# Attention inner pipeline: PSUM banks 4 and 5 exchange the turned-back values and the context transpose, with the tensor engine's waits rewritten to match

A Trainium2 kernel in raw Bass, reviewed for correctness before it was run.

## The reference

~~~python
import numpy as np
import jax
import jax.numpy as jnp
def _softmax(x, axis=-1):
    return jax.nn.softmax(x, axis=axis)
def _gelu(x):
    return jax.nn.gelu(x, approximate=True)
def _silu(x):
    return jax.nn.silu(x)
def _sigmoid(x):
    return jax.nn.sigmoid(x)
def _layernorm(x, axis=-1, eps=1e-05):
    m = jnp.mean(x, axis=axis, keepdims=True)
    v = jnp.var(x, axis=axis, keepdims=True)
    return (x - m) / jnp.sqrt(v + eps)
def _scatter_add(tgt, idx, src, axis=0):
    return tgt.at[idx].add(src)
def _segment_sum(src, seg, n):
    return jax.ops.segment_sum(src, seg, n)
kernel_name = 'mk_flamingo_gated_d2_seqx_r8_8f7188'
def setup_inputs(seed: int=0):
    np.random.seed(seed)
    _w = jnp.asarray
    def _rec_inputs():
        import jax
        import jax.numpy as jnp
        _rk = jax.random.key(seed)
        x = 7.22e-05 + 1 * jax.random.normal(jax.random.fold_in(_rk, 1), (16, 128, 128), jnp.float32)
        _lenS = 128 - jax.random.randint(jax.random.fold_in(_rk, 7), (16,), 0, max(1, 128 // 4) + 1, jnp.int32)
        _lenS2 = 120 - jax.random.randint(jax.random.fold_in(_rk, 8), (16,), 0, max(1, 120 // 4) + 1, jnp.int32)
        _ctx_1024P = jax.random.normal(jax.random.fold_in(_rk, 11), (16, 16, 128), jnp.float32)
        _ctx_1024c = jax.random.dirichlet(jax.random.fold_in(_rk, 511), 0.3 * jnp.ones((16,), jnp.float32), (16, 120))
        _ctx_1024t = jnp.einsum('bsk,bkd->bsd', _ctx_1024c, _ctx_1024P)
        _ctx_1024t = _ctx_1024t * jax.lax.rsqrt(jnp.mean(jnp.square(_ctx_1024t)) + 1e-12) * 0.953939
        ctx_1024 = 4.13588e-05 + 0.999923 * (_ctx_1024t + 0.3 * jax.random.normal(jax.random.fold_in(_rk, 611), (16, 120, 128), jnp.float32))
        _validS = jnp.arange(128)[None, :] < _lenS[:, None]
        _validS2 = jnp.arange(120)[None, :] < _lenS2[:, None]
        _causal = jnp.tril(jnp.ones((128, 128), dtype=bool))
        mask_Bx1xSxS2_bk1 = jnp.broadcast_to(_validS2[:, None, None, :], (16, 1, 128, 120))
        _g = jax.random.normal(jax.random.fold_in(_rk, 9001), (2, 2), jnp.float32)
        _g = jnp.sign(_g) * jnp.maximum(jnp.abs(_g), 1.0) + (_g == 0) * 1.0
        g_xattn = _g[0]
        g_ffn = _g[1]
        return (x, ctx_1024, mask_Bx1xSxS2_bk1, g_xattn, g_ffn)
    x, ctx_1024, mask_Bx1xSxS2_bk1, g_xattn, g_ffn = _rec_inputs()
    def _L0_xattn_setup():
        import jax, jax.numpy as jnp
        import numpy as np
        B, S, D, H = (4, 256, 128, 16)
        HD = D // H
        key = jax.random.key(seed)
        ks = jax.random.split(key, 12)
        scale = 1.0 / np.sqrt(D)
        inp = {'queries': jax.random.normal(ks[0], (B, S, D), jnp.float32), 'keys': jax.random.normal(ks[1], (B, S, D), jnp.float32), 'values': jax.random.normal(ks[2], (B, S, D), jnp.float32), 'mask': jax.random.randint(ks[3], (B, 1, S, S), 0, 2).astype(bool), 'Wq': jax.random.normal(ks[4], (D, D), jnp.float32) * scale, 'bq': jnp.zeros((D,), jnp.float32), 'Wk': jax.random.normal(ks[5], (D, D), jnp.float32) * scale, 'bk': jnp.zeros((D,), jnp.float32), 'Wv': jax.random.normal(ks[6], (D, D), jnp.float32) * scale, 'bv': jnp.zeros((D,), jnp.float32), 'Wo': jax.random.normal(ks[7], (D, D), jnp.float32) * scale, 'bo': jnp.zeros((D,), jnp.float32)}
        return inp
    _L0_xattn_all = _L0_xattn_setup()
    _L0_xattn_in = {k: v for k, v in _L0_xattn_all.items() if k in ('Wq', 'bq', 'Wk', 'bk', 'Wv', 'bv', 'Wo', 'bo')}
    del _L0_xattn_all
    def _L0_ffn_setup():
        import jax, jax.numpy as jnp
        import numpy as np
        B, S, D, E, H, K = (4, 256, 128, 8, 64, 2)
        key = jax.random.key(seed)
        ks = jax.random.split(key, 11)
        sc = 0.02
        return {'x': jax.random.normal(ks[0], (B, S, D), dtype=jnp.float32), 'gate_W': jax.random.normal(ks[1], (D, E), dtype=jnp.float32) * sc, 'W1': jax.random.normal(ks[2], (E, D, H), dtype=jnp.float32) * sc, 'b1': jnp.zeros((E, H), dtype=jnp.float32), 'W2': jax.random.normal(ks[3], (E, H, D), dtype=jnp.float32) * sc, 'b2': jnp.zeros((E, D), dtype=jnp.float32), 'Ws1': jax.random.normal(ks[4], (D, H), dtype=jnp.float32) * sc, 'bs1': jnp.zeros((H,), dtype=jnp.float32), 'Ws2': jax.random.normal(ks[5], (H, D), dtype=jnp.float32) * sc, 'bs2': jnp.zeros((D,), dtype=jnp.float32), 'route_scale': jnp.ones((), dtype=jnp.float32)}
    _L0_ffn_all = _L0_ffn_setup()
    _L0_ffn_in = {k: v for k, v in _L0_ffn_all.items() if k in ('gate_W', 'W1', 'b1', 'W2', 'b2', 'Ws1', 'bs1', 'Ws2', 'bs2', 'route_scale')}
    del _L0_ffn_all
    def _L1_xattn_setup():
        import jax, jax.numpy as jnp
        import numpy as np
        MODEL_DIM = 128
        HEADS = 16
        HEAD_DIM = MODEL_DIM // HEADS
        OUT_DIM = 128
        B, S = (2, 256)
        def _split_heads(x):
            b, s, _ = x.shape
            return x.reshape(b, s, HEADS, HEAD_DIM).transpose(0, 2, 1, 3)
        key = jax.random.key(seed)
        ks = jax.random.split(key, 10)
        scale = 1.0 / np.sqrt(MODEL_DIM)
        return {'query': jax.random.normal(ks[0], (B, S, MODEL_DIM), dtype=jnp.float32), 'bank': jax.random.normal(ks[1], (B, S, MODEL_DIM), dtype=jnp.float32), 'Wq': jax.random.normal(ks[2], (MODEL_DIM, MODEL_DIM), dtype=jnp.float32) * scale, 'bq': jnp.zeros((MODEL_DIM,), dtype=jnp.float32), 'Wk': jax.random.normal(ks[3], (MODEL_DIM, MODEL_DIM), dtype=jnp.float32) * scale, 'bk': jnp.zeros((MODEL_DIM,), dtype=jnp.float32), 'Wv': jax.random.normal(ks[4], (MODEL_DIM, MODEL_DIM), dtype=jnp.float32) * scale, 'bv': jnp.zeros((MODEL_DIM,), dtype=jnp.float32), 'Wo': jax.random.normal(ks[5], (OUT_DIM, MODEL_DIM), dtype=jnp.float32) * scale, 'bo': jnp.zeros((OUT_DIM,), dtype=jnp.float32)}
    _L1_xattn_all = _L1_xattn_setup()
    _L1_xattn_in = {k: v for k, v in _L1_xattn_all.items() if k in ('Wq', 'bq', 'Wk', 'bk', 'Wv', 'bv', 'Wo', 'bo')}
    del _L1_xattn_all
    def _L1_ffn_setup():
        import jax, jax.numpy as jnp
        import numpy as np
        DIM = 128
        def _reference_tuple_inner(x, W_r, W_k, W_v, mu_r, mu_k):
            B, T, C = x.shape
            x_prev = jnp.concatenate([jnp.zeros((B, 1, C), x.dtype), x[:, :-1, :]], axis=1)
            xr = mu_r * x + (1.0 - mu_r) * x_prev
            xk = mu_k * x + (1.0 - mu_k) * x_prev
            r = jax.nn.sigmoid(jnp.einsum('btc,dc->btd', xr, W_r))
            k = jnp.einsum('btc,dc->btd', xk, W_k)
            k_act = jnp.square(jax.nn.relu(k))
            out = r * jnp.einsum('btc,dc->btd', k_act, W_v)
            new_state = x[:, -1, :]
            return (out, new_state)
        key = jax.random.key(seed)
        ks = jax.random.split(key, 6)
        B, T, C = (8, 256, DIM)
        x = jax.random.normal(ks[0], (B, T, C), dtype=jnp.float32)
        s = 1.0 / np.sqrt(C)
        W_r = jax.random.uniform(ks[1], (C, C), jnp.float32, -s, s)
        W_k = jax.random.uniform(ks[2], (C, C), jnp.float32, -s, s)
        W_v = jax.random.uniform(ks[3], (C, C), jnp.float32, -s, s)
        mu_r = jax.random.uniform(ks[4], (C,), jnp.float32)
        mu_k = jax.random.uniform(ks[5], (C,), jnp.float32)
        return {'x': x, 'W_r': W_r, 'W_k': W_k, 'W_v': W_v, 'mu_r': mu_r, 'mu_k': mu_k}
    _L1_ffn_all = _L1_ffn_setup()
    _L1_ffn_in = {k: v for k, v in _L1_ffn_all.items() if k in ('W_r', 'W_k', 'W_v', 'mu_r', 'mu_k')}
    del _L1_ffn_all
    return {'x': x, 'ctx_1024': ctx_1024, 'mask_Bx1xSxS2_bk1': mask_Bx1xSxS2_bk1, 'g_xattn': g_xattn, 'g_ffn': g_ffn, 'L0_xattn_Wq': _L0_xattn_in['Wq'], 'L0_xattn_bq': _L0_xattn_in['bq'], 'L0_xattn_Wk': _L0_xattn_in['Wk'], 'L0_xattn_bk': _L0_xattn_in['bk'], 'L0_xattn_Wv': _L0_xattn_in['Wv'], 'L0_xattn_bv': _L0_xattn_in['bv'], 'L0_xattn_Wo': _L0_xattn_in['Wo'], 'L0_xattn_bo': _L0_xattn_in['bo'], 'L0_ffn_gate_W': _L0_ffn_in['gate_W'], 'L0_ffn_W1': _L0_ffn_in['W1'], 'L0_ffn_b1': _L0_ffn_in['b1'], 'L0_ffn_W2': _L0_ffn_in['W2'], 'L0_ffn_b2': _L0_ffn_in['b2'], 'L0_ffn_Ws1': _L0_ffn_in['Ws1'], 'L0_ffn_bs1': _L0_ffn_in['bs1'], 'L0_ffn_Ws2': _L0_ffn_in['Ws2'], 'L0_ffn_bs2': _L0_ffn_in['bs2'], 'L0_ffn_route_scale': _L0_ffn_in['route_scale'], 'L1_xattn_Wq': _L1_xattn_in['Wq'], 'L1_xattn_bq': _L1_xattn_in['bq'], 'L1_xattn_Wk': _L1_xattn_in['Wk'], 'L1_xattn_bk': _L1_xattn_in['bk'], 'L1_xattn_Wv': _L1_xattn_in['Wv'], 'L1_xattn_bv': _L1_xattn_in['bv'], 'L1_xattn_Wo': _L1_xattn_in['Wo'], 'L1_xattn_bo': _L1_xattn_in['bo'], 'L1_ffn_W_r': _L1_ffn_in['W_r'], 'L1_ffn_W_k': _L1_ffn_in['W_k'], 'L1_ffn_W_v': _L1_ffn_in['W_v'], 'L1_ffn_mu_r': _L1_ffn_in['mu_r'], 'L1_ffn_mu_k': _L1_ffn_in['mu_k']}
def reference(x, ctx_1024, mask_Bx1xSxS2_bk1, g_xattn, g_ffn, L0_xattn_Wq, L0_xattn_bq, L0_xattn_Wk, L0_xattn_bk, L0_xattn_Wv, L0_xattn_bv, L0_xattn_Wo, L0_xattn_bo, L0_ffn_gate_W, L0_ffn_W1, L0_ffn_b1, L0_ffn_W2, L0_ffn_b2, L0_ffn_Ws1, L0_ffn_bs1, L0_ffn_Ws2, L0_ffn_bs2, L0_ffn_route_scale, L1_xattn_Wq, L1_xattn_bq, L1_xattn_Wk, L1_xattn_bk, L1_xattn_Wv, L1_xattn_bv, L1_xattn_Wo, L1_xattn_bo, L1_ffn_W_r, L1_ffn_W_k, L1_ffn_W_v, L1_ffn_mu_r, L1_ffn_mu_k):
    import jax
    import jax.numpy as jnp
    def _L0_xattn_ref(queries, keys, values, mask, Wq, bq, Wk, bk, Wv, bv, Wo, bo):
        import jax, jax.numpy as jnp
        import numpy as np
        B, S, D, H = (4, 256, 128, 16)
        HD = D // H
        b, sq, d = queries.shape
        def split_heads(x):
            return x.reshape(b, x.shape[1], H, HD).transpose(0, 2, 1, 3)
        q = split_heads(queries @ Wq + bq)
        k = split_heads(keys @ Wk + bk)
        v = split_heads(values @ Wv + bv)
        scores = jnp.einsum('bhqd,bhkd->bhqk', q, k) / jnp.sqrt(jnp.float32(HD))
        scores = jnp.where(mask, jnp.float32(-1000000000000000.0), scores)
        attn = jax.nn.softmax(scores, axis=-1)
        ctx = jnp.einsum('bhqk,bhkd->bhqd', attn, v)
        ctx = ctx.transpose(0, 2, 1, 3).reshape(b, sq, d)
        return ctx @ Wo + bo
    def _L0_ffn_ref(x, gate_W, W1, b1, W2, b2, Ws1, bs1, Ws2, bs2, route_scale):
        import jax, jax.numpy as jnp
        import numpy as np
        B, S, D, E, H, K = (4, 256, 128, 8, 64, 2)
        scores = jax.nn.sigmoid(x @ gate_W) * route_scale
        topk_scores, topk_idx = jax.lax.top_k(scores, K)
        topk_w = topk_scores / topk_scores.sum(-1, keepdims=True)
        onehot = jax.nn.one_hot(topk_idx, E, dtype=x.dtype)
        gate_full = jnp.einsum('bsk,bske->bse', topk_w, onehot)
        h = jax.nn.gelu(jnp.einsum('bsd,edh->bseh', x, W1) + b1, approximate=False)
        y = jnp.einsum('bseh,ehd->bsed', h, W2) + b2
        expert_out = jnp.einsum('bse,bsed->bsd', gate_full, y)
        shared = jax.nn.gelu(x @ Ws1 + bs1, approximate=False) @ Ws2 + bs2
        return expert_out + shared
    def _L1_xattn_ref(query, bank, Wq, bq, Wk, bk, Wv, bv, Wo, bo):
        import jax, jax.numpy as jnp
        import numpy as np
        MODEL_DIM = 128
        HEADS = 16
        HEAD_DIM = MODEL_DIM // HEADS
        OUT_DIM = 128
        B, S = (2, 256)
        def _split_heads(x):
            b, s, _ = x.shape
            return x.reshape(b, s, HEADS, HEAD_DIM).transpose(0, 2, 1, 3)
        q = _split_heads(query @ Wq.T + bq)
        k = _split_heads(bank @ Wk.T + bk)
        v = _split_heads(bank @ Wv.T + bv)
        score_scale = jnp.sqrt(jnp.float32(HEAD_DIM))
        scores = jnp.einsum('bhqd,bhkd->bhqk', q / score_scale, k)
        attn = jax.nn.softmax(scores, axis=-1)
        ctx = jnp.einsum('bhqk,bhkd->bhqd', attn, v)
        b, h, sq, hd = ctx.shape
        ctx = ctx.transpose(0, 2, 1, 3).reshape(b, sq, MODEL_DIM)
        return ctx @ Wo.T + bo
    def _L1_ffn_ref(x, W_r, W_k, W_v, mu_r, mu_k):
        import jax, jax.numpy as jnp
        import numpy as np
        DIM = 128
        def _reference_tuple_inner(x, W_r, W_k, W_v, mu_r, mu_k):
            B, T, C = x.shape
            x_prev = jnp.concatenate([jnp.zeros((B, 1, C), x.dtype), x[:, :-1, :]], axis=1)
            xr = mu_r * x + (1.0 - mu_r) * x_prev
            xk = mu_k * x + (1.0 - mu_k) * x_prev
            r = jax.nn.sigmoid(jnp.einsum('btc,dc->btd', xr, W_r))
            k = jnp.einsum('btc,dc->btd', xk, W_k)
            k_act = jnp.square(jax.nn.relu(k))
            out = r * jnp.einsum('btc,dc->btd', k_act, W_v)
            new_state = x[:, -1, :]
            return (out, new_state)
        return _reference_tuple_inner(x, W_r, W_k, W_v, mu_r, mu_k)[0]
    x = x + jnp.tanh(g_xattn[0]) * _L0_xattn_ref(_layernorm(x, axis=-1), ctx_1024, ctx_1024, mask_Bx1xSxS2_bk1, L0_xattn_Wq, L0_xattn_bq, L0_xattn_Wk, L0_xattn_bk, L0_xattn_Wv, L0_xattn_bv, L0_xattn_Wo, L0_xattn_bo)
    x = x + jnp.tanh(g_ffn[0]) * _L0_ffn_ref(_layernorm(x, axis=-1), L0_ffn_gate_W, L0_ffn_W1, L0_ffn_b1, L0_ffn_W2, L0_ffn_b2, L0_ffn_Ws1, L0_ffn_bs1, L0_ffn_Ws2, L0_ffn_bs2, L0_ffn_route_scale)
    x = x + jnp.tanh(g_xattn[1]) * _L1_xattn_ref(_layernorm(x, axis=-1), ctx_1024, L1_xattn_Wq, L1_xattn_bq, L1_xattn_Wk, L1_xattn_bk, L1_xattn_Wv, L1_xattn_bv, L1_xattn_Wo, L1_xattn_bo)
    x = x + jnp.tanh(g_ffn[1]) * _L1_ffn_ref(_layernorm(x, axis=-1), L1_ffn_W_r, L1_ffn_W_k, L1_ffn_W_v, L1_ffn_mu_r, L1_ffn_mu_k)
    return x
_drawn_inputs = setup_inputs
def setup_inputs(seed=0):
    import zlib
    import numpy as np
    out = dict(_drawn_inputs(seed))
    spreads = {'g_ffn': (-1.0, 0.6),
     'L0_xattn_bq': (0.0, 0.365),
     'L0_xattn_bk': (0.0, 0.8),
     'L0_xattn_bv': (0.0, 0.1),
     'L0_xattn_bo': (0.0, 0.1),
     'L0_ffn_b1': (0.0, 0.8),
     'L0_ffn_b2': (0.0, 0.1),
     'L0_ffn_bs1': (0.0, 0.8),
     'L0_ffn_bs2': (0.0, 0.1),
     'L1_xattn_bq': (0.0, 0.441),
     'L1_xattn_bk': (0.0, 0.8),
     'L1_xattn_bv': (0.0, 0.1),
     'L1_xattn_bo': (0.0, 0.1)}
    factors = {'L0_ffn_W1': 6.899,
     'L0_ffn_W2': 6.217,
     'L0_ffn_Ws1': 4.812,
     'L0_ffn_Ws2': 4.361,
     'L1_ffn_W_r': 3.769,
     'L1_ffn_mu_r': 8.0}
    for name, (base, spread) in spreads.items():
        noise = np.random.default_rng([zlib.crc32(name.encode()), seed]).standard_normal(out[name].shape)
        drawn = base * np.exp(spread * noise) if base else spread * noise
        out[name] = jnp.asarray(drawn.astype(out[name].dtype))
    for name, factor in factors.items():
        out[name] = (out[name] * factor).astype(out[name].dtype)
    return out
~~~

## The kernel before

This version passed the check below.

Parts that the change does not touch are left out, as marked.

~~~python
import concourse.bass as bass
from concourse import mybir
from contextlib import ExitStack
F32 = mybir.dt.float32
BF16 = mybir.dt.bfloat16
U8 = mybir.dt.uint8
ALU = mybir.AluOpType
ACT = mybir.ActivationFunctionType
AX = mybir.AxisListType
B, S, SK, D = 16, 128, 120, 128
H, HD = 16, 8
E, HID = 8, 64
PARTS = 3
STACK = PARTS * PARTS * HD
ROWS = STACK + PARTS
VW, CW = 32, 16
NG, GB = 4, 4
GT, GK = GB * S, GB * SK
UNITS, UH = 4, 4
LAYERS = 2
MASKED = -float(2 ** 50)
EPS = 1e-5
SCALE = float(HD) ** -0.5
K_STEPS, Q_STEPS, V_STEP, TURN_STEP = (2, 3, 4), (6, 7, 8), 10, 0
LAG = 10
NBLK = E * HID // 128
MASK_K = (1, 3,)
def gated_blocks(nc, x, ctxT, mask, wts, w2sh, bcols, brows, gates, ident, identh, negidh, sel, rank, onesrows, out):
    ctx = ExitStack()
    with ctx:
        def sb(name, shape, dt=F32):
            return ctx.enter_context(nc.sbuf_tensor(name, shape, dt))
        def sem(name):
            return ctx.enter_context(nc.semaphore(name))
        X = sb("X", [S, B, D])
        CT = sb("CT", [D, B * SK])
        WT = sb("WT", [128, 21 * 128])
        W2S = sb("W2S", [HID + E + 1, 128])
        BC = sb("BC", [128, 13])
        BR = sb("BR", [128, LAYERS, 128])
        GA = sb("GA", [128, 5])
        TG = sb("TG", [128, 4])
        IDF = sb("IDF", [128, 128])
        IDH = sb("IDH", [128, 128], BF16)
        NEG = sb("NEG", [128, 128], BF16)
        SEL = sb("SEL", [128, NBLK * 128], BF16)
        RANK = sb("RANK", [128, B, E])
        MU8 = sb("MU8", [S, B, SK], U8)
        MB = sb("MB", [S, B, SK], BF16)
        MT = sb("MT", [SK, B, S], BF16)
# ... lines 51 to 62 left out
        QS = [sb(f"QS{i}", [ROWS, 2, H, GT // 2], BF16) for i in range(2)]
        KS = [sb(f"KS{i}", [ROWS, 2, H, GK // 2], BF16) for i in range(2)]
        VS = [sb(f"VS{i}", [SK, GB, H // 2, 6 * HD]) for i in range(3)]
# ... lines 66 to 69 left out
        P = [sb(f"P{i}", [SK, H, S]) for i in range(2)]
        cx = [sb(f"cx{i}", [128, 2 * S]) for i in range(2)]
        rec = sb("rec", [S, H])
        cn = [sb(f"cn{i}", [S, D]) for i in range(2)]
        cT = [sb(f"cT{i}", [D, S]) for i in range(2)]
        XT4 = sb("XT4", [D, NG, GT])
        FF = sb("FF", [128, 10, GT])
# ... lines 77 to 102 left out
        bank = [ctx.enter_context(nc.psum_tensor(f"bank{i}", [128, 512], F32)) for i in range(8)]
        qparts = nc.dram_tensor("qparts", [2, 2, PARTS, HD, H, GT // 2], BF16).ap()
        kparts = nc.dram_tensor("kparts", [2, 2, PARTS, HD, H, GK // 2], BF16).ap()
        def W(i, n=128):
            return WT[:, i * 128:i * 128 + n]
        WQ, WK, WV, WO = [0, 4], [1, 5], [2, 6], [3, 7]
        W1, WSH, WGATE, W2, WR, WKK, WVV = 8, 12, 13, 14, 18, 19, 20
# ... lines 110 to 122 left out
        qm_done = sem("qm_done"); max_done = sem("max_done"); nm_ok = sem("nm_ok")
        nt_done = sem("nt_done"); nt_evac = sem("nt_evac"); m_ld = [sem("m_ld0"), sem("m_ld1")]; m_last = sem("m_last")
        km_done = sem("km_done"); exp_done = sem("exp_done")
        pv_done = sem("pv_done"); cx_ok = sem("cx_ok"); cb_done = sem("cb_done"); cn_ok = sem("cn_ok"); ct_done = sem("ct_done"); ct_evac = sem("ct_evac")
        op_done = sem("op_done"); xa_ok = sem("xa_ok")
        lg_done = sem("lg_done"); lg_evac = sem("lg_evac"); g_ok = sem("g_ok"); gt_done = sem("gt_done"); gt_evac = sem("gt_evac"); gp_evac = sem("gp_evac")
        h_done = sem("h_done"); h_act = sem("h_act"); gb_done = sem("gb_done"); hs_ok = sem("hs_ok")
        y_done = sem("y_done"); xf_ok = sem("xf_ok")
        xd_ok = sem("xd_ok"); xr_ok = sem("xr_ok"); xk_ok = sem("xk_ok")
        r_done = sem("r_done"); r_act = sem("r_act"); kk_done = sem("kk_done"); kr_ok = sem("kr_ok"); ks_ok = sem("ks_ok")
        vv_done = sem("vv_done"); y_ok = sem("y_ok"); xo_ok = sem("xo_ok"); xo_last = sem("xo_last"); wv_ok = sem("wv_ok"); o_out = sem("o_out")
        block = ctx.enter_context(nc.Block())
        def bseq(Bi):
            return Bi % B, Bi // GB, Bi % GB
        NB = LAYERS * B
        KVB = bank[6]
        QB = bank[7]
        QS_BANK = [bank[0], bank[1], bank[7]]
        def norm_at(L, s):
            G, p = prep_at(L, s + 1)
            if s >= 0 and p == 0 and G != L * NG + 1 and G != NG:
                return 2 * L, G % NG
            g = ffn_norm_at(s)
            return (2 * L + 1, g) if g is not None and s < B else None
        FILL = B + 1
        def prep_at(L, s):
            g, p = divmod(s + 5, GB)
            G = L * NG + g
            return (G, p) if g <= NG and G < LAYERS * NG else (None, None)
        def ffn_norm_at(s):
            g, r = divmod(s - 10, GB)
            return g if s >= 10 and r == 0 and g < NG - 1 else None
        def ffn_turn_at(s):
            return NG - 2 if s == B + 3 else ffn_norm_at(s) if s < B else None
        CHUNKS = [(0, 4), (4, 8), (8, 12), (12, 15), (15, 16)]
        LAST = len(CHUNKS) - 1
        def q_bank(G):
            return QB if G % NG == 0 else KVB
        def turn_bank(phase, g):
            if phase in (0, 2):
                return q_bank(g)
            return KVB if phase == 3 or g < NG - 1 else QB
        def out_bank(Bi):
            return bank[5] if Bi >= B + 10 else KVB
        LN_ORDER = [(0, 0), (0, 1), (0, 2), (0, 3), (1, 0), (1, 1), (1, 2), (1, 3),
                    (2, 0), (2, 1), (2, 2), (2, 3), (3, 0), (3, 1), (3, 2), (3, 3), (3, 4)]
        def ln_no(phase, g):
            return LN_ORDER.index((phase, g))
        def filled_k(U):
            return UNITS <= U < B * UNITS and U % UNITS in MASK_K
        def fills_k(U):
            return sum(filled_k(i) for i in range(U))
        @block.sync
        def _(sp):
            def x_load(g):
                sp.dma_start(X[:, GB * g:GB * g + GB, :], x[GB * g:GB * g + GB, :, :].rearrange("b s d -> s b d")).then_inc(x_in[g], 16)
            x_load(0)
            sp.dma_start(IDF[:, :], ident).then_inc(w_in, 16)
            sp.dma_start(WT[:, 0:2 * 128], wts[:, 0:2 * 128]).then_inc(w_in, 16)
            sp.dma_start(CT[:, 0:GK], ctxT[:, 0:GK]).then_inc(c_in, 16)
            sp.dma_start(BC[:, :], bcols).then_inc(w_in, 16)
            sp.dma_start(NEG[:, :], negidh).then_inc(w_in, 16)
            sp.dma_start(CT[:, GK:], ctxT[:, GK:]).then_inc(c_in2, 16)
            def later_loads(i):
                if i == 0:
                    sp.dma_start(WT[:, 4 * 128:W1 * 128], wts[:, 4 * 128:W1 * 128]).then_inc(w_in3, 16)
                    x_load(2)
                    x_load(3)
                if i == 1:
                    sp.dma_start(WT[:, W1 * 128:W2 * 128], wts[:, W1 * 128:W2 * 128]).then_inc(w_in2, 16)
                if i == 2:
                    sp.dma_start(WT[:, W2 * 128:], wts[:, W2 * 128:]).then_inc(w_in2, 16)
                if i == 3:
                    sp.wait_ge(pool_c, 13)
                    sp.dma_start(W2S[:, :], w2sh).then_inc(w_in2, 16)
                    sp.dma_start(SEL[0:PARTS * E, :], sel).then_inc(w_in2, 16)
                    sp.dma_start(RANK[:, :, :], rank).then_inc(w_in2, 16)
            def k_store(G):
                sp.wait_ge(k_evac, PARTS * (G + 1))
                if G >= 2:
                    for f in range(2):
                        sp.wait_ge(k_ld[G % 2][f], 16 * PARTS * (G // 2))
# ... lines 205 to 237 left out
            for L in range(LAYERS):
# ... lines 239 to 257 left out
                if L == 0:
                    q_store(NG)
                    q_load(NG, 0)
                    q_load(NG, 1)
            sp.wait_ge(nt_evac, NB)
            for p in range(1, PARTS):
                sp.dma_start(QS[1][STACK + p:STACK + p + 1, 1, :, S:2 * S], nmT[1][p * H:(p + 1) * H, :]).then_inc(m_last, 16)
# ... lines 265 to 272 left out
        def _(po):
# ... lines 274 to 301 left out
            def max_rows(Bi):
                b, G, k = bseq(Bi)
                po.wait_ge(nt_evac, Bi + 1)
                if G >= 2 and k % 2 == 0:
                    po.wait_ge(km_done, (GB * (G - 2) + k + 2) * UNITS)
                for p in range(PARTS if Bi < NB - 1 else 1):
                    po.dma_start(QS[G % 2][STACK + p:STACK + p + 1, k // 2, :, (k % 2) * S:(k % 2 + 1) * S],
                                 nmT[Bi % 2][p * H:(p + 1) * H, :]).then_inc(m_ld[Bi % 2], 16)
# ... lines 310 to 317 left out
            for L in range(LAYERS):
# ... lines 319 to 333 left out
                else:
                    x_difference(1)
                    max_rows(NB - 1)
                    ln_rstd_(ln_no(3, 2))
                    x_difference(2)
# ... lines 339 to 346 left out
        def _(v):
            n_chain = [0]
            def mark(ins):
                n_chain[0] += 1
                ins.then_inc(dve_c, 1)
                return n_chain[0]
            def link(ins):
                v.wait_ge(dve_c, mark(ins))
# ... lines 355 to 382 left out
                        v.wait_ge(xt_done, n)
                for k in (i, i + 1):
                    ins = nc.vector.tensor_scalar(xn[:, k, :], X[:, GB * g + k, :], mv[:, k, 0:1], rstd[:, k:k + 1],
                                                  ALU.subtract, ALU.mult)
                if i + 2 == GB:
                    ins.then_inc(xn_ok, 1)
            def ln(phase, g):
                ln_statistics(phase, g, 0)
                ln_statistics(phase, g, 2)
                ln_aggregate(phase, g)
            def ln_apply(phase, g):
                ln_normalise(phase, g, 0)
                ln_normalise(phase, g, 2)
            def row_max(Bi, r):
                U = Bi * UNITS + r
                v.wait_ge(qm_done, U + 1)
                if r == 0 and Bi >= 2:
                    v.wait_ge(nm_ok, Bi - 1)
                ins = nc.vector.tensor_reduce(nmx[Bi % 2][:, UH * r:UH * r + UH],
                                              QS_BANK[U % 3][:, 0:UH * SK].rearrange("p (h k) -> p h k", k=SK),
                                              AX.X, ALU.max, negate=True)
                ins.then_inc(max_done, 1)
            def parts_and_normalise(Bi, Bn):
                a = Bi is not None
                c = Bn is not None
                if a:
                    i = Bi % 2
                    v.wait_ge(max_done, UNITS * (Bi + 1))
                    if Bi >= 1:
                        v.wait_ge(nm_ok, Bi)
                    if Bi >= 2:
                        v.wait_ge(nt_done, Bi - 1)
                    first = mark(nc.vector.tensor_copy(nmp[i][:, 0, :], nmx[i][:, :]))
                if c:
                    v.wait_ge(cb_done, Bn + 1)
                    if Bn >= 1:
                        v.wait_ge(cn_ok, Bn)
                    if Bn >= 2:
                        v.wait_ge(ct_done, Bn - 1)
                    pv = bank[4][:, 2 * S:4 * S].rearrange("p (h c) -> p h c", c=CW)
                if a:
                    v.wait_ge(dve_c, first)
                    second = mark(nc.vector.tensor_tensor(nmr[:, :], nmx[i][:, :], nmp[i][:, 0, :], ALU.subtract))
                if c:
                    total = mark(nc.vector.reciprocal(rec[:, :], pv[:, :, HD]))
                if a:
                    v.wait_ge(dve_c, second)
                    third = mark(nc.vector.tensor_copy(nmp[i][:, 1, :], nmr[:, :]))
                if c:
                    v.wait_ge(dve_c, total)
                    nc.vector.tensor_tensor(cn[Bn % 2][:, :].rearrange("p (h d) -> p h d", d=HD), pv[:, :, 0:HD],
                                            rec[:, :].unsqueeze(2).broadcast_to([S, H, HD]), ALU.mult).then_inc(cn_ok, 1)
                if a:
                    v.wait_ge(dve_c, third)
                    nc.vector.tensor_tensor(nmp[i][:, 2, :], nmr[:, :], nmp[i][:, 1, :], ALU.subtract).then_inc(nm_ok, 1)
            def add_attention(Bi):
                b, G, k = bseq(Bi)
                v.wait_ge(op_done, Bi + 1)
                if k == 0:
                    v.wait_ge(xb_ok, G + 1)
                nc.vector.scalar_tensor_tensor(X[:, b, :], out_bank(Bi)[:, 0:128], TG[:, 2 * (Bi // B):2 * (Bi // B) + 1],
                                               X[:, b, :], ALU.mult, ALU.add).then_inc(xa_ok, 1)
            def bias_row(L):
                v.wait_ge(bo_done, LAYERS)
                v.wait_ge(w_in1, 64)
                v.wait_ge(tg_ok, 1)
                link(nc.vector.tensor_tensor(tgbo[:, L, :], bank[4][:, 128 * L:128 * L + 128], BR[:, L, :], ALU.add))
                nc.vector.tensor_scalar(tgbo[:, L, :], tgbo[:, L, :], TG[:, 2 * L:2 * L + 1], None, ALU.mult).then_inc(bo_ok, 1)
            def last_k(G):
                v.wait_ge(k_done, PARTS * (G + 1))
                L = G // NG
                nc.vector.tensor_scalar(kp[:, PARTS - 1, :], KVB[:, 0:GK], BC[:, 2 * L + 1:2 * L + 2], None, ALU.add).then_inc(k_evac, 1)
            def last_q(G):
                v.wait_ge(q_done, PARTS * (G + 1))
                L = G // NG
                nc.vector.tensor_scalar(qp[:, PARTS - 1, :], q_bank(G)[:, :], BC[:, 2 * L:2 * L + 1], None, ALU.add).then_inc(q_evac, 1)
            ln(0, 0)
            ln_apply(0, 0)
            v.wait_ge(w_in, 64)
# ... lines 462 to 477 left out
            def wide(x, lo, hi):
                return x[:, lo:hi].unsqueeze(2).broadcast_to([S, hi - lo, E])
            def best(src, m, oh, lo, hi):
                e = eq[:, lo:hi, :]
# ... lines 482 to 693 left out
        def _(a):
# ... lines 695 to 715 left out
            def xt_copy(phase, g):
# ... lines 717 to 719 left out
                if phase == 1:
                    nc.scalar.activation(XT4[:, g, :], src, ACT.Copy).then_inc(xt_evac, 1)
                elif phase == 3:
                    lo, hi = CHUNKS[g]
                    nc.scalar.activation(xsh[:, lo:hi, 1:S + 1], src[:, 0:(hi - lo) * S].rearrange("p (b s) -> p b s", s=S), ACT.Copy).then_inc(xt_evac, 1)
                else:
                    nc.scalar.activation(xnT[:, :], src, ACT.Copy).then_inc(xt_evac, 1)
            def q_part(G, p):
                a.wait_ge(q_done, PARTS * G + p + 1)
                if G >= 1 and p == 0:
                    a.wait_ge(q_st, 16 * PARTS * G)
                L = G // NG
                nc.scalar.activation(qp[:, p, :], q_bank(G)[:, :], ACT.Identity, bias=BC[:, 2 * L:2 * L + 1]).then_inc(q_evac, 1)
            def k_part(G, p):
# ... lines 734 to 736 left out
                L = G // NG
                nc.scalar.activation(kp[:, p, :], KVB[:, 0:GK], ACT.Identity, bias=BC[:, 2 * L + 1:2 * L + 2]).then_inc(k_evac, 1)
            def v_copy(G):
                a.wait_ge(v_done, G + 1)
                if G >= 3:
                    a.wait_ge(pv_done, GB * (G - 2))
                nc.scalar.activation(VS[G % 3][:, :, :, :].rearrange("p b h (c d) -> p (b h) c d", d=HD)[:, :, 0:5:4, :],
                                     KVB[0:SK, :].rearrange("p (m c d) -> p m c d", c=2, d=HD), ACT.Copy).then_inc(v_evac, 1)
            def mask_copy(i):
                a.wait_ge(mt_done, i + 1)
                half = B // 2
                nc.scalar.activation(MT[:, half * i:half * i + half, :],
                                     bank[2 + i][:, :].bitcast(BF16)[0:SK, :].rearrange("p (b s) -> p b s", s=S), ACT.Copy).then_inc(mt_ok, 1)
            def fill_k(U):
                a.wait_ge(exp_done, U - 1)
                nc.scalar.activation(bank[2 + U % 2][0:SK, :].rearrange("p (h s) -> p h s", s=S),
                                     MT[:, U // UNITS, :].unsqueeze(1).broadcast_to([SK, UH, S]), ACT.Copy).then_inc(km_fill, 1)
            def nt_copy(Bi):
                a.wait_ge(nt_done, Bi + 1)
                if Bi >= 2:
                    a.wait_ge(m_ld[Bi % 2], 48 * (Bi // 2))
                nc.scalar.activation(nmT[Bi % 2][:, :], bank[5][:, :].bitcast(BF16)[0:PARTS * H, 0:S], ACT.Copy).then_inc(nt_evac, 1)
            def exps(Bi, r):
                U = Bi * UNITS + r
                a.wait_ge(km_done, U + 1)
                if r == 0 and Bi >= 2:
                    a.wait_ge(pv_done, Bi - 1)
                hh = slice(UH * r, UH * r + UH)
                src = bank[2 + U % 2][0:SK, :].rearrange("p (h s) -> p h s", s=S)
                nc.scalar.activation(P[Bi % 2][:, hh, :], src, ACT.Exp, scale=SCALE).then_inc(exp_done, 1)
            def cx_copy(Bi):
                a.wait_ge(pv_done, Bi + 1)
                if Bi >= 2:
                    a.wait_ge(cb_done, Bi - 1)
                nc.scalar.activation(cx[Bi % 2][:, :], bank[4][:, 0:2 * S], ACT.Copy).then_inc(cx_ok, 1)
            def ct_copy(Bi):
                a.wait_ge(ct_done, Bi + 1)
                if Bi >= 2:
                    a.wait_ge(op_done, Bi - 1)
                nc.scalar.activation(cT[Bi % 2][:, :], bank[5][:, 0:128], ACT.Copy).then_inc(ct_evac, 1)
            def prep(G, u):
                for p in range(PARTS):
                    if u == K_STEPS[p] + 1 and G != NG + 1:
                        k_part(G, p)
                    if u == Q_STEPS[p] + 1 and G != NG:
                        q_part(G, p)
                if u == V_STEP + 1:
                    v_copy(G)
                if u == TURN_STEP + 1 and G != NG:
                    xt_copy(2 * (G // NG), G % NG)
            k_part(0, 0)
            xt_copy(0, 0)
            k_part(0, 1)
            for p in range(PARTS - 1):
                q_part(0, p)
            first_q_store()
            v_copy(0)
            a.wait_ge(w_in1, 64)
            nc.scalar.activation(TG[:, :], GA[:, 0:4], ACT.Tanh).then_inc(tg_ok, 1)
            first_q_load(0)
            first_q_load(1)
            def logit_exp(g):
                a.wait_ge(lg_done, g + 1)
                nc.scalar.activation(sc[:, GB * g:GB * g + GB, :], KVB[:, 0:GB * E].rearrange("p (b e) -> p b e", e=E),
                                     ACT.Exp, scale=-1.0).then_inc(lg_evac, 1)
            def last_logit_exps():
                a.wait_ge(lg_done, NG)
                nc.scalar.activation(sc[:, B // 2:B, :], QB[:, 0:2 * GB * E].rearrange("p (b e) -> p b e", e=E),
                                     ACT.Exp, scale=-1.0).then_inc(lg_evac, 2)
            def gt_copy(g):
                a.wait_ge(gt_done, g + 1)
                nc.scalar.activation(gpT[0:PARTS * E, :], bank[5][:, :].bitcast(BF16)[0:PARTS * E, 512:1024], ACT.Copy).then_inc(gp_evac, 1)
                if g >= 2:
                    a.wait_ge(y_done, g - 1)
                nc.scalar.activation(h5[g % 2][HID:HID + E + 1, :], bank[6][HID:HID + E + 1, :], ACT.Copy).then_inc(gt_evac, 1)
            def gelu(g, k):
                j = g * (NBLK + 1) + k
                a.wait_ge(h_done, j + 1)
                if k < NBLK:
# ... lines 816 to 836 left out
            def last_drain():
# ... lines 838 to 842 left out
                cx_copy(B + 12)
                nt_copy(NB - 1)
                e(56)
                k_relu(0)
# ... lines 847 to 873 left out
            for L in range(LAYERS):
                for u in range(UNITS):
                    prep(L * NG + 1, u)
                for s in range(B + 6 if L == 0 else B):
                    G, p = prep_at(L, s)
                    for r in range(UNITS):
# ... lines 880 to 892 left out
                        U = UNITS * s + r - LAG
# ... lines 894 to 929 left out
                else:
                    last_drain()
        @block.tensor
        def _(pe):
            mm = nc.tensor.matmul
            kv_reader = [None]
            q_reader = [None]
# ... lines 937 to 948 left out
            def turn(phase, g):
# ... lines 950 to 954 left out
                for i in range(CHUNKS[g][1] - CHUNKS[g][0] if phase == 3 else GB):
                    last = nc.tensor.transpose(o[:, i * S:(i + 1) * S], xn[:, i, :], IDF[:, :])
                last.then_inc(xt_done, 1)
                reader[0] = (xt_evac, n + 1)
            def q_proj(G, p):
# ... lines 960 to 969 left out
            def v_proj(G):
                L, g = G // NG, G % NG
                bank_read(kv_reader)
                for i in range(GB):
                    c = (g * GB + i) * SK
                    last = mm(KVB[0:SK, i * D:(i + 1) * D], CT[:, c:c + SK], W(WV[L]), start=True, stop=True)
                last.then_inc(v_done, 1)
                kv_reader[0] = (v_evac, G + 1)
            def bias_product(L):
                mm(bank[4][:, 128 * L:128 * L + 128], BC[:, 11 + L:12 + L].broadcast_to([128, 128]), W(WO[L]), start=True, stop=True).then_inc(bo_done, 1)
            def scores_q(Bi, r):
                b, G, k = bseq(Bi)
                U = Bi * UNITS + r
# ... lines 983 to 991 left out
                       MB[:, b, :].unsqueeze(1).broadcast_to([S, UH, SK]), start=True, stop=False, skip_group_check=True)
                for j in range(UH):
                    h = UH * r + j
                    last = mm(o[:, j * SK:(j + 1) * SK], QS[G % 2][0:STACK, k // 2, h, (k % 2) * S:(k % 2 + 1) * S],
                              KS[G % 2][0:STACK, k // 2, h, (k % 2) * SK:(k % 2 + 1) * SK], start=not masked, stop=True, skip_group_check=True)
                last.then_inc(qm_done, 1)
            def scores_k(Bi, r):
                b, G, k = bseq(Bi)
                U = Bi * UNITS + r
                o = bank[2 + U % 2]
                if filled_k(U):
                    pe.wait_ge(km_fill, fills_k(U + 1))
                elif U >= 2:
                    pe.wait_ge(exp_done, U - 1)
                else:
                    pe.wait_ge(mt_ok, U + 1)
                if r == 0 and Bi < NB - 1:
                    pe.wait_ge(m_ld[Bi % 2], 48 * (Bi // 2 + 1))
                elif r == 0:
                    pe.wait_ge(m_ld[Bi % 2], 48 * (Bi // 2) + 16)
                    pe.wait_ge(m_last, 32)
                masked = Bi < B and not filled_k(U)
                if masked:
                    mm(o[0:SK, :].rearrange("p (h s) -> p h s", s=S), MB[:, b, :],
                       IDH[:, :].unsqueeze(1).broadcast_to([S, UH, S]), start=True, stop=False, skip_group_check=True)
                for j in range(UH):
                    h = UH * r + j
                    last = mm(o[0:SK, j * S:(j + 1) * S], KS[G % 2][0:ROWS, k // 2, h, (k % 2) * SK:(k % 2 + 1) * SK],
                              QS[G % 2][0:ROWS, k // 2, h, (k % 2) * S:(k % 2 + 1) * S], start=not masked and not filled_k(U), stop=True, skip_group_check=True)
                last.then_inc(km_done, 1)
            def turn_mask(i):
                half = B // 2
                for b in range(half):
                    last = nc.tensor.transpose(bank[2 + i][:, :].bitcast(BF16)[0:SK, b * S:b * S + S], MB[:, half * i + b, :], IDH[:, :])
                last.then_inc(mt_done, 1)
            def turn_max(Bi):
                pe.wait_ge(nm_ok, Bi + 1)
                if Bi >= 1:
                    pe.wait_ge(nt_evac, Bi)
                if Bi % B >= 5:
                    pe.wait_ge(ct_evac, Bi - 4)
                elif Bi >= B:
                    pe.wait_ge(ct_evac, B)
                    pe.wait_ge(gt_evac, NG)
                nc.tensor.transpose(bank[5][:, :].bitcast(BF16)[0:PARTS * H, 0:S],
                                    nmp[Bi % 2][:, :, :].rearrange("p c h -> p (c h)"), IDH[:, :]).then_inc(nt_done, 1)
            def values(Bi):
                b, G, k = bseq(Bi)
                pe.wait_ge(exp_done, UNITS * (Bi + 1))
                if Bi >= 1:
                    pe.wait_ge(cn_ok, Bi)
                else:
                    pe.wait_ge(bo_ok, LAYERS)
                if Bi == B:
                    pe.wait_ge(xf_ok, NG)
                if k == 0:
                    pe.wait_ge(v_evac, G + 1)
                for i in range(2):
                    for c in range(2):
                        for j in range(4):
                            h = 8 * i + 2 * j + c
                            last = mm(bank[4][VW * j:VW * (j + 1), i * S:(i + 1) * S],
                                      VS[G % 3][:, k, h // 2, CW * c:CW * c + VW], P[Bi % 2][:, h, :],
                                      start=(c == 0), stop=(c == 1), skip_group_check=True)
                last.then_inc(pv_done, 1)
            def turn_back(Bi):
                pe.wait_ge(cx_ok, Bi + 1)
                for i in range(2):
                    last = nc.tensor.transpose(bank[4][:, (2 + i) * S:(3 + i) * S], cx[Bi % 2][:, i * S:(i + 1) * S], IDF[:, :])
                last.then_inc(cb_done, 1)
            def turn_ctx(Bi):
                pe.wait_ge(cn_ok, Bi + 1)
                pe.wait_ge(nt_evac, min(Bi + 5, B * (Bi // B + 1)))
                if Bi > B + 10:
                    pe.wait_ge(xa_ok, Bi)
                nc.tensor.transpose(bank[5][:, 0:128], cn[Bi % 2][:, :], IDF[:, :]).then_inc(ct_done, 1)
            def out_proj(Bi):
                pe.wait_ge(ct_evac, Bi + 1)
                if Bi >= B + 10:
                    pe.wait_ge(xa_ok, Bi)
                else:
                    bank_read(kv_reader)
                    kv_reader[0] = (xa_ok, Bi + 1)
                mm(out_bank(Bi)[:, 0:128], cT[Bi % 2][:, :], W(WO[Bi // B]), start=True, stop=True).then_inc(op_done, 1)
            def prep(G, u):
                if u in K_STEPS and G != NG + 1:
                    k_proj(G, K_STEPS.index(u))
                if u == TURN_STEP and G != NG:
                    turn(2 * (G // NG), G % NG)
                if u in Q_STEPS and G != NG:
                    q_proj(G, Q_STEPS.index(u))
                if u == V_STEP:
                    v_proj(G)
            def hidden(g, k):
                j = g * (NBLK + 1) + k
                if j >= 2:
                    pe.wait_ge(h_act, j - 1)
                if k < NBLK:
                    mm(bank[j % 2][:, :], W(W1 + k), XT4[:, g, :], start=True, stop=True).then_inc(h_done, 1)
                else:
                    mm(bank[j % 2][:, :], W(WSH), XT4[:, g, :], start=True, stop=True).then_inc(h_done, 1)
            def turn_gates(g):
                pe.wait_ge(g_ok, g // 2 + 1)
                if g >= 1:
                    pe.wait_ge(gt_evac, g)
                else:
                    pe.wait_ge(xa_ok, B)
                if g in (0, NG - 1):
                    bank_read(kv_reader)
                for i in range(GB):
                    nc.tensor.transpose(bank[5][:, :].bitcast(BF16)[0:PARTS * E, 512 + i * S:512 + (i + 1) * S],
                                        gp[:, GB * g + i, :, :].rearrange("p c e -> p (c e)"), IDH[:, :])
                for i in range(GB):
                    last = nc.tensor.transpose(bank[6][0:HID + E + 1, i * S:(i + 1) * S], gx[:, GB * g + i, :], IDF[:, :])
                last.then_inc(gt_done, 1)
            def logits(g):
                o, reader, c = (KVB, kv_reader, 0) if g < NG // 2 else (QB, q_reader, (g - NG // 2) * GB)
                if g < NG - 1:
                    bank_read(reader)
                for i in range(GB):
                    last = mm(o[:, (c + i) * E:(c + i + 1) * E], XT4[:, g, i * S:(i + 1) * S], W(WGATE, E), start=True, stop=True)
                last.then_inc(lg_done, 1)
                if g != NG - 2:
                    reader[0] = (lg_evac, g + 1)
            def gate_rows(g, k):
                i = g * NBLK + k
                if k == 0:
                    pe.wait_ge(gp_evac, g + 1)
                if i >= 2:
                    pe.wait_ge(hs_ok, i - 1)
                mm(bank[2 + i % 2][:, :], SEL[:, k * 128:(k + 1) * 128], gpT[:, :], start=True, stop=True).then_inc(gb_done, 1)
            def moe_out(g, i):
                if i == 0:
                    pe.wait_ge(hs_ok, (g + 1) * NBLK)
                    pe.wait_ge(h_act, (g + 1) * (NBLK + 1))
                    pe.wait_ge(gt_evac, g + 1)
                    if g == 0:
                        pe.wait_ge(cn_ok, B)
                    else:
                        pe.wait_ge(xf_ok, g)
                for k in range(NBLK + 1):
                    lhs = hT[g % 2][:, k, i * S:(i + 1) * S] if k < NBLK else h5[g % 2][:, i * S:(i + 1) * S]
                    rhs = W(W2 + k) if k < NBLK else W2S[:, :]
                    last = mm(bank[4][:, i * D:(i + 1) * D], lhs, rhs, start=(k == 0), stop=(k == NBLK))
                if i == GB - 1:
                    last.then_inc(y_done, 1)
            def k_mix(c):
                lo, hi = CHUNKS[c]
                pe.wait_ge(xk_ok, c + 1)
                if c == 0:
                    pe.wait_ge(max_done, NB * UNITS)
                else:
                    pe.wait_ge(ks_ok, c)
                mm(bank[0][:, 0:(hi - lo) * S], W(WKK), xk[c % 2][:, 0:hi - lo, :].rearrange("p b s -> p (b s)"), start=True, stop=True).then_inc(kk_done, 1)
            def r_mix(c):
                lo, hi = CHUNKS[c]
                pe.wait_ge(xr_ok, c + 1)
                if c >= 1:
                    pe.wait_ge(r_act, c)
                else:
                    pe.wait_ge(xa_ok, B + 10)
                for i in range(hi - lo):
                    last = mm(QB[:, i * D:(i + 1) * D], xr[c % 2][:, i, :], W(WR), start=True, stop=True)
                last.then_inc(r_done, 1)
            def v_mix(c):
                lo, hi = CHUNKS[c]
                pe.wait_ge(ks_ok, c + 1)
                if c >= 1:
                    pe.wait_ge(y_ok, c)
                else:
                    pe.wait_ge(wv_ok, 1)
                for i in range(hi - lo):
                    last = mm(bank[1][:, i * D:(i + 1) * D], ksq[c % 2][:, i * S:(i + 1) * S], WV2[:, :], start=True, stop=True)
                last.then_inc(vv_done, 1)
            def last_drain():
                def k(U):
                    scores_k(B + U // UNITS, U % UNITS)
                k(54)
                k(55)
                values(B + 12)
                pe.wait_ge(ct_evac, B + 11)
                turn_max(NB - 1)
                k(56)
                k_mix(0)
                k(57)
                pe.wait_ge(nt_evac, NB)
                out_proj(B + 10)
                turn_back(B + 12)
# ... lines 1180 to 1233 left out
            for L in range(LAYERS):
                for u in range(UNITS):
                    prep(L * NG + 1, u)
                for s in range(B + 6 if L == 0 else B):
                    G, p = prep_at(L, s)
                    for r in range(UNITS):
# ... lines 1240 to 1245 left out
                        U = UNITS * s + r - LAG
# ... lines 1247 to 1323 left out
def kernel(**inputs):
# ... lines 1325 to 1331 left out
    def pad(w):
        o = np.zeros((128, 128), f)
        o[:w.shape[0], :w.shape[1]] = w
        return o
    w1 = a["L0_ffn_W1"].transpose(1, 0, 2).reshape(D, E * HID)
    w2 = a["L0_ffn_W2"].reshape(E * HID, D)
    def by_feature(w):
        return w.reshape(*w.shape[:-1], H, HD).swapaxes(-1, -2).reshape(w.shape)
    blocks = [by_feature(a["L0_xattn_Wq"]), by_feature(a["L0_xattn_Wk"]), a["L0_xattn_Wv"], a["L0_xattn_Wo"],
              by_feature(a["L1_xattn_Wq"].T), by_feature(a["L1_xattn_Wk"].T), a["L1_xattn_Wv"].T, a["L1_xattn_Wo"].T]
# ... lines 1342 to 1372 left out
    for name, v in arrays.items():
        v = np.ascontiguousarray(v)
        named[f"in_{name}"] = v
        args.append(nc.dram_tensor(f"in_{name}", v.shape, mb.dt.from_np(v.dtype), kind="ExternalInput").ap())
    out = nc.dram_tensor("out_0", (B, S, D), mb.dt.float32, kind="ExternalOutput").ap()
    gated_blocks(nc, *args, out)
    r = run(nc, [named], core_ids=[0])
    return r.results[0]["out_0"]
~~~

## The change

The values product and its transpose back used to share bank 4, so each `values` had to wait until the vector engine had normalised the previous sequence. The change sends `turn_back` to the upper half of bank 5 and `turn_ctx` to the upper half of bank 4. `values` then waits only for an older context evacuation, and `turn_ctx` no longer waits for the max transpose. The last sequences of layer 1 keep the old placement, because `out_proj` uses bank 5 there.

~~~diff
--- before.py
+++ after.py
@@ -161,8 +161,12 @@
         def turn_bank(phase, g):
             if phase in (0, 2):
                 return q_bank(g)
             return KVB if phase == 3 or g < NG - 1 else QB
+        def back_bank(Bi):
+            return (bank[5] if Bi < B + 11 else bank[4])[:, 2 * S:4 * S]
+        def ctx_bank(Bi):
+            return bank[4][:, 2 * S:3 * S] if Bi < B + 10 else bank[5][:, 0:S]
         def out_bank(Bi):
             return bank[5] if Bi >= B + 10 else KVB
         LN_ORDER = [(0, 0), (0, 1), (0, 2), (0, 3), (1, 0), (1, 1), (1, 2), (1, 3),
                     (2, 0), (2, 1), (2, 2), (2, 3), (3, 0), (3, 1), (3, 2), (3, 3), (3, 4)]
@@ -418,9 +422,9 @@
                     if Bn >= 1:
                         v.wait_ge(cn_ok, Bn)
                     if Bn >= 2:
                         v.wait_ge(ct_done, Bn - 1)
-                    pv = bank[4][:, 2 * S:4 * S].rearrange("p (h c) -> p h c", c=CW)
+                    pv = back_bank(Bn).rearrange("p (h c) -> p h c", c=CW)
                 if a:
                     v.wait_ge(dve_c, first)
                     second = mark(nc.vector.tensor_tensor(nmr[:, :], nmx[i][:, :], nmp[i][:, 0, :], ALU.subtract))
                 if c:
@@ -772,9 +776,9 @@
             def ct_copy(Bi):
                 a.wait_ge(ct_done, Bi + 1)
                 if Bi >= 2:
                     a.wait_ge(op_done, Bi - 1)
-                nc.scalar.activation(cT[Bi % 2][:, :], bank[5][:, 0:128], ACT.Copy).then_inc(ct_evac, 1)
+                nc.scalar.activation(cT[Bi % 2][:, :], ctx_bank(Bi), ACT.Copy).then_inc(ct_evac, 1)
             def prep(G, u):
                 for p in range(PARTS):
                     if u == K_STEPS[p] + 1 and G != NG + 1:
                         k_part(G, p)
@@ -1027,20 +1031,22 @@
             def turn_max(Bi):
                 pe.wait_ge(nm_ok, Bi + 1)
                 if Bi >= 1:
                     pe.wait_ge(nt_evac, Bi)
-                if Bi % B >= 5:
-                    pe.wait_ge(ct_evac, Bi - 4)
+                if Bi % B >= 4:
+                    pe.wait_ge(cn_ok, Bi - 3)
                 elif Bi >= B:
                     pe.wait_ge(ct_evac, B)
                     pe.wait_ge(gt_evac, NG)
                 nc.tensor.transpose(bank[5][:, :].bitcast(BF16)[0:PARTS * H, 0:S],
                                     nmp[Bi % 2][:, :, :].rearrange("p c h -> p (c h)"), IDH[:, :]).then_inc(nt_done, 1)
             def values(Bi):
                 b, G, k = bseq(Bi)
                 pe.wait_ge(exp_done, UNITS * (Bi + 1))
-                if Bi >= 1:
+                if Bi >= B + 12:
                     pe.wait_ge(cn_ok, Bi)
+                elif Bi >= 2:
+                    pe.wait_ge(ct_evac, Bi - 1)
                 else:
                     pe.wait_ge(bo_ok, LAYERS)
                 if Bi == B:
                     pe.wait_ge(xf_ok, NG)
@@ -1055,17 +1061,20 @@
                                       start=(c == 0), stop=(c == 1), skip_group_check=True)
                 last.then_inc(pv_done, 1)
             def turn_back(Bi):
                 pe.wait_ge(cx_ok, Bi + 1)
+                if Bi < B + 11:
+                    pe.wait_ge(nt_evac, min(Bi + 4, B * (Bi // B + 1)))
                 for i in range(2):
-                    last = nc.tensor.transpose(bank[4][:, (2 + i) * S:(3 + i) * S], cx[Bi % 2][:, i * S:(i + 1) * S], IDF[:, :])
+                    last = nc.tensor.transpose(back_bank(Bi)[:, i * S:(i + 1) * S], cx[Bi % 2][:, i * S:(i + 1) * S], IDF[:, :])
                 last.then_inc(cb_done, 1)
             def turn_ctx(Bi):
                 pe.wait_ge(cn_ok, Bi + 1)
-                pe.wait_ge(nt_evac, min(Bi + 5, B * (Bi // B + 1)))
+                if Bi >= B + 10:
+                    pe.wait_ge(nt_evac, min(Bi + 5, NB))
                 if Bi > B + 10:
                     pe.wait_ge(xa_ok, Bi)
-                nc.tensor.transpose(bank[5][:, 0:128], cn[Bi % 2][:, :], IDF[:, :]).then_inc(ct_done, 1)
+                nc.tensor.transpose(ctx_bank(Bi), cn[Bi % 2][:, :], IDF[:, :]).then_inc(ct_done, 1)
             def out_proj(Bi):
                 pe.wait_ge(ct_evac, Bi + 1)
                 if Bi >= B + 10:
                     pe.wait_ge(xa_ok, Bi)
@@ -1125,9 +1134,9 @@
                     pe.wait_ge(hs_ok, (g + 1) * NBLK)
                     pe.wait_ge(h_act, (g + 1) * (NBLK + 1))
                     pe.wait_ge(gt_evac, g + 1)
                     if g == 0:
-                        pe.wait_ge(cn_ok, B)
+                        pe.wait_ge(ct_evac, B)
                     else:
                         pe.wait_ge(xf_ok, g)
                 for k in range(NBLK + 1):
                     lhs = hT[g % 2][:, k, i * S:(i + 1) * S] if k < NBLK else h5[g % 2][:, i * S:(i + 1) * S]
~~~

## The check

The check is the build for the chip, then a run in the instruction-level simulator with its race detector on. The run must end, and the outputs must be finite and agree with the reference within bounds. The ways it can end:

A. it passes
B. a data race: two accesses to the same memory (SBUF, PSUM or DRAM) that nothing orders, a PSUM bank conflict among them
C. a semaphore race: a wait that different increments can meet, or an increment or clear that is not ordered with a wait and can change what the wait sees
D. deadlock or hang: instructions wait on each other for ever, whether the build finds the cycle, the simulator stops, or the run times out
E. NaN or inf turns up in an output or on the way
F. wrong values: finite, but they differ from the reference by more than the check allows
G. a read of memory that was never written or still holds another tile's data, or an access out of bounds
H. the build refuses the kernel: no space, an operand or instruction that the hardware rules do not allow, or a check of the builder such as low-precision accumulation
I. the chip stops the program with an error

## The review, before the run

The main loops of PE, ACT and DVE are not shown. Their order is inferred from `last_drain` and the old waits. At step s, PE appears to run `values(s-4)`, `turn_max(s-1)`, then `turn_back(s-4)` and `turn_ctx(s-5)` in some order.

**Bank 4, values against context.** `values(Bi)` waits `ct_evac >= Bi-1`, so `ct_copy(Bi-2)` has left bank 4. This is right if `turn_ctx(Bi-1)` is issued after `values(Bi)`, which the old waits imply. `cx_copy(Bi-1)` is covered by the `cx_ok` wait in `turn_back(Bi-1)`. Safe.

**Bank 4 at the MoE.** `moe_out(0)` now waits `ct_evac, B`, and `values(B)` still waits `xf_ok, NG`. Safe.

**Bank 5, steady state.** `turn_back(Bi)` waits for `nt_copy(Bi+3)`. `turn_max(Bi)` waits `cn_ok >= Bi-3`, so normalise(Bi-4) has finished reading. Since `turn_max(s-1)` precedes `turn_back(s-4)`, that wait also protects `turn_back(s-4)` from normalise(s-5). Safe while `turn_max` runs.

**Bank 5 at the gates.** `turn_gates(0)` waits `xa_ok, B`. `turn_max(B..B+3)` waits `ct_evac, B` and `gt_evac, NG`. Safe.

**End of layer 1.**
- `turn_back(B+11)` goes to bank 4 after `values(B+11)` waited `ct_evac >= B+10`.
- `turn_ctx(B+10)` goes to bank 5 behind `nt_evac >= B+15`.
- `values(B+12)` waits `cn_ok`.
- `last_drain` keeps `pe.wait_ge(ct_evac, B + 11)` before `turn_max(NB-1)`.

All four hold.

**Tail of layer 0: least trusted.** The last `turn_max` of layer 0 is Bi=15, at s=16. It waits `cn_ok >= 12`, which covers normalise(11) and so `turn_back(12)`. At s=17 to 19, PE runs `turn_back(13)`, `(14)` and `(15)` with no `turn_max` in front.

`turn_back(13)` overwrites `bank[5][:, 2*S:4*S]`, which DVE reads in normalise(12). Its waits are `cx_ok >= 14` and `nt_evac >= 16`, and neither depends on normalise(12). `values(13)` used to wait `cn_ok >= 13` and now waits `ct_evac >= 12`, which proves only normalise(11). The only remaining wait for `cn_ok >= 13` is in `turn_ctx(12)`.

So the order of `turn_ctx(s-5)` and `turn_back(s-4)` decides.

- **`turn_back` first.** The tail has an unordered PE write over a DVE read of the same bytes. `out_proj(s-6)` waits `xa_ok` only for add_attention(s-7), which probably precedes that normalise on DVE. The K/Q preparation that would read `xa_ok` sooner has ended by s=15.
- **`turn_ctx` first.** The tail is covered, but `turn_ctx(s-5)` writes bank 4 while ACT's `cx_copy(s-4)` may be reading columns 0:2S. The change removes the `nt_evac` wait for `Bi < B + 10`. The `scores_k` waits reach `exps(U-2)`; where ACT issues it against `cx_copy` in the main loop is not shown.

Disjoint columns do not help the second case. The Trainium skill's PSUM page says two engines on one bank and quadrant collide whatever the address. Each order therefore seems to lack one wait, unless a hidden line supplies it. In the tail the real time gap is probably wide, so the numbers would likely stay right while the ordering is absent.

**Deadlock.** `turn_back` needs `turn_max(Bi+3)` earlier on PE, which matches the drain. `turn_max` needs the `cn_ok` that `values` needed at nearly the same point. `values` now needs `ct_copy(Bi-2)` ahead of `cx_copy(Bi)` on ACT. The drain agrees, since no `ct_copy` stands between `cx_copy(B+12)` and `nt_copy(NB-1)`. Low risk.

**Shapes and numerics.** `back_bank` is [128, 256] and `ctx_bank` is [128, 128], both fp32 and inside one bank. Writer and reader use the same helper, so the layer 1 switch is consistent. Each accumulation pair in `values` closes before another group opens in its quadrant of bank 4. No arithmetic changes.

**Semaphore counts.** No increment is added or removed, and all thresholds are reachable.

A 0.20, B 0.68, C 0.02, D 0.05, E 0.01, F 0.02, G 0.01, H 0.01, I 0.00

Forecast: B

## The result

The version failed with a data race.

~~~text
PsumBankConflict: PSUM bank conflict (core 0): PE WRITE(bank5) and the earlier DVE READ(bank5) both use PSUM bank 5, partitions 0-31, and nothing orders them: the earlier instruction is DVE instruction #244 and engine PE is only synchronized with DVE instructions through #242. Two engines may not access one 2048-byte PSUM bank within the same 32-partition quadrant at the same time, reads included and whether or not their bytes overlap (here partitions 0-127 on DVE and 0-127 on PE): the bank is one single-ported RAM per partition and the hardware does not arbitrate. On trn2 the NEFF runs to completion and NRT reports TRAINIUM_NC_ERROR_TYPE_PSUM_COLLISION (NRT_EXEC_COMPLETED_WITH_ERR, code 1004), a colliding read can return corrupted data and a colliding Activation or DVE write is mostly dropped; measured for every pairing of a PE write, an Activation read or write and a DVE read or write in one block, clean across quadrants and across banks. Order the two with a semaphore wait, or put them on different banks. (neuron-cc's scheduler fences such pairs, in a pass concourse does not run; Tile serializes the accesses to each PSUM bank.)
Prior Instruction I-1188 : DVE TensorTensor wait:S[dve_c]>=105 out=[dt.float32@cn0_set:[[128, 128], [1, 128]]] in=[dt.float32@bank5_set+256:[[512, 128], [16, 16], [1, 8]], dt.float32@rec_set:[[16, 128], [1, 16], [0, 8]]] op=AluOpType.mult  update:S[cn_ok]++1
Current Instruction I-4326 :  PE Matmult wait:S[nt_evac]>=16 out=[dt.float32@bank5_set+256:[[512, 128], [1, 128]]] in=[dt.float32@IDF_set:[[128, 128], [1, 128]], dt.float32@cx1_set:[[256, 128], [1, 128]]] start_tensor_calc=True stop_tensor_calc=True is_transpose=True tile_size=(128, 128) tile_position=(0, 0) 
~~~

## The repair

A later version passed the same check. Against the failing version:

~~~diff
--- before.py
+++ after.py
@@ -1058,18 +1058,20 @@
                             h = 8 * i + 2 * j + c
                             last = mm(bank[4][VW * j:VW * (j + 1), i * S:(i + 1) * S],
                                       VS[G % 3][:, k, h // 2, CW * c:CW * c + VW], P[Bi % 2][:, h, :],
                                       start=(c == 0), stop=(c == 1), skip_group_check=True)
                 last.then_inc(pv_done, 1)
             def turn_back(Bi):
                 pe.wait_ge(cx_ok, Bi + 1)
                 if Bi < B + 11:
                     pe.wait_ge(nt_evac, min(Bi + 4, B * (Bi // B + 1)))
+                    if Bi >= 1:
+                        pe.wait_ge(cn_ok, Bi)
                 for i in range(2):
                     last = nc.tensor.transpose(back_bank(Bi)[:, i * S:(i + 1) * S], cx[Bi % 2][:, i * S:(i + 1) * S], IDF[:, :])
                 last.then_inc(cb_done, 1)
             def turn_ctx(Bi):
                 pe.wait_ge(cn_ok, Bi + 1)
                 if Bi >= B + 10:
                     pe.wait_ge(nt_evac, min(Bi + 5, NB))
                 if Bi > B + 10:
                     pe.wait_ge(xa_ok, Bi)
~~~

## Why

**What ordered the reuse before.** `turn_back(Bi)` overwrites an area of PSUM that DVE reads when it normalises sequence Bi-1. Before the change, `values(Bi)` waited `pe.wait_ge(cn_ok, Bi)`. `values(Bi)` runs on PE before `turn_back(Bi)`, because the latter needs `cx_ok` from `cx_copy(Bi)`, which needs `pv_done`. That wait therefore also protected `turn_back(Bi)`.

**What the change did.** `turn_back` moved to the upper half of bank 5 for `Bi < B + 11`. For `2 <= Bi < B + 12`, `values` now waits `pe.wait_ge(ct_evac, Bi - 1)`. That proves `ct_copy(Bi-2)` is done, and through `turn_ctx(Bi-2)` that normalise(Bi-2) is done. It proves nothing about normalise(Bi-1).

The waits in `turn_back` are now `cx_ok, Bi + 1`, kept from before, and the new `nt_evac, min(Bi + 4, B * (Bi // B + 1))`. Both count ACT's work. Neither by itself waits for normalise(Bi-1).

In the middle of layer 0 the needed wait comes from elsewhere. `turn_max(Bi+3)` waits `cn_ok >= (Bi+3) - 3 = Bi`, and it precedes `turn_back(Bi)` on PE, since `turn_back(Bi)` needs its evacuation. This works while `turn_max(Bi+3)` belongs to the same layer, so up to Bi = 12. For Bi = 13, 14 and 15 the `min` clamps to 16. The last `turn_max` of the layer, number 15, gave only `cn_ok >= 12`.

**How the message fits.** The PE instruction waits `nt_evac>=16`. With B = 16 the `min` gives 16 only for Bi = 12 to 15. Its source is `cx1`, so Bi is odd: 13 or 15. The DVE instruction writes `cn0`, so its sequence is even, and it increments `cn_ok`. It is the multiply in `parts_and_normalise`, reading `bank5_set+256`, the area that PE then writes.

The pair is normalise(12) with `turn_back(13)`, or normalise(14) with `turn_back(15)`; the print does not say which. PE was synchronised with DVE only through #242, and the read is #244.

The message also settles the order of the calls at that point. `turn_ctx(Bi-1)` waits `cn_ok >= Bi`. Had it come before `turn_back(Bi)` on PE, PE would have been synchronised with that read. So `turn_back(Bi)` comes first.

**The repair.** It adds two lines to `turn_back`, inside the bank 5 branch: `if Bi >= 1:` and `pe.wait_ge(cn_ok, Bi)`. DVE runs its normalises in order, and each waits for the previous `cn_ok`. So `cn_ok >= Bi` means normalise(Bi-1) and every earlier one has finished reading. The write cannot start while that read runs, on any trip of that branch.

This cures the fault. It does not hide the conflict from the checker. For trips where `turn_max(Bi+3)` already waited for the same value, the new wait repeats it. The repair has no other lines: the exchange of banks, the `values` wait and the removed `nt_evac` wait all stay as in the failing version, and the repaired version passed.

The review's other suspicion was `turn_ctx` writing bank 4 against `cx_copy`. With `turn_back(Bi)` ahead of `turn_ctx(Bi-1)`, it is closed by `pe.wait_ge(cx_ok, Bi + 1)`.

**Not settled.** The prints do not show which of the two trips was reported, or how far apart the two accesses lay in time.

## On a chip

The Trainium skill's PSUM page says that a TensorE write and a VectorE read that meet on one bank and quadrant raise `PSUM_COLLISION` (status 1004) and that the read mostly gets wrong data. Here the bytes overlap as well, so a write that came early would also replace values not yet normalised. Whether the two would in fact meet in time on a chip is not shown; only the missing order is.

## The review in hindsight

The review was right in letter, place and cause. The deciding step was to run the new waits past the last `turn_max` of layer 0: "Its waits are `cx_ok >= 14` and `nt_evac >= 16`, and neither depends on normalise(12)." It then compared the old and new waits of `values(13)` and found that the new one proves only normalise(11).

It left the order of `turn_ctx` and `turn_back` open and named a separate hazard for each order. The main loop that fixes this order is left out above, so that was fair; the message confirms its first branch.

One remark rested on nothing printed: "In the tail the real time gap is probably wide, so the numbers would likely stay right". No line or message gives the timing of the two accesses.

## What to carry to other kernels

When a change weakens a wait, list every later instruction on that engine that relied on it, and give each its own proof that the last reader of its buffer (in PSUM, of its bank) is done. If the proof comes from another call running a few trips ahead, check the last trips, where that call has stopped and a `min` clamps the threshold. A wait on one engine's evacuation does not by itself cover another engine's read of the same PSUM bank: look for the chain of waits that links the two on that trip.
